# A change to a kernel

A Trainium2 kernel in raw Bass. Each change is traced through the code before it is run; then its result is given, and at the end why.

## The inputs

From the reference program:

~~~python
kernel_name = 'mk_xattn_ffn_d1_seqx_r4_475a6a'
~~~

The reference program's inputs, by name, type and shape:

~~~text
x: float32 [2, 512, 512]
ctx_2048: float32 [2, 1024, 512]
L0_xattn_q_w: float32 [512, 512]
L0_xattn_q_b: float32 [512]
L0_xattn_k_w: float32 [512, 512]
L0_xattn_k_b: float32 [512]
L0_xattn_v_w: float32 [512, 512]
L0_xattn_v_b: float32 [512]
L0_xattn_k_img_w: float32 [512, 512]
L0_xattn_k_img_b: float32 [512]
L0_xattn_v_img_w: float32 [512, 512]
L0_xattn_v_img_b: float32 [512]
L0_xattn_o_w: float32 [512, 512]
L0_xattn_o_b: float32 [512]
L0_xattn_norm_q_w: float32 [512]
L0_xattn_norm_k_w: float32 [512]
L0_xattn_norm_k_img_w: float32 [512]
L0_ffn_in_gamma: float32 [512]
L0_ffn_in_beta: float32 [512]
L0_ffn_agg_w: float32 [512, 512]
L0_ffn_agg_b: float32 [512]
L0_ffn_pn_gamma: float32 [512]
L0_ffn_pn_beta: float32 [512]
L0_ffn_d1_w: float32 [512, 2048]
L0_ffn_d1_b: float32 [2048]
L0_ffn_d2_w: float32 [2048, 512]
L0_ffn_d2_b: float32 [512]
L0_ffn_bc_w: float32 [512, 512]
L0_ffn_bc_b: float32 [512]
L0_ffn_gate_w: float32 [512, 512]
L0_ffn_gate_b: float32 [512]
L0_ffn_out_gamma: float32 [512]
L0_ffn_out_beta: float32 [512]
~~~

## The kernel

This version passes the check below. Parts that the changes do not touch are left out, as marked.

~~~python
from contextlib import ExitStack
import numpy as np
import concourse.bass as bass
from concourse import mybir
F32 = mybir.dt.float32
F32R = mybir.dt.float32r
ALU = mybir.AluOpType
ACT = mybir.ActivationFunctionType
AX = mybir.AxisListType
P = 128
D = 512
KC = D // P
# ... lines 13 to 16 left out
IMG_CHUNK = IMG // P
NH = 16
HD = D // NH
HPG = P // HD
NG = NH // HPG
QH = TOK // 2
NU = 2 * NB * NG
CH = KEYS // P
PAIRS = 6
NP = 4
ORDER = (3, 4, 5, 6, 7, 2, 0, 1)
N_ADDED = 5
HALF_1_DONE = 1 + max(ORDER.index(c) for c in range(4, 8))
NX = 4
XS = 6
MIX_DVE = (7,)
F_AT = (110, 114, 117, 120, 124)
# ... lines 34 to 40 stand in the diff
COLS = ['L0_xattn_q_b', 'L0_xattn_k_b', 'L0_xattn_k_img_b', 'L0_xattn_norm_q_w', 'L0_xattn_norm_k_w',
        'L0_xattn_norm_k_img_w', 'L0_xattn_v_b', 'L0_xattn_v_img_b', 'L0_ffn_in_gamma', 'L0_ffn_in_beta',
        'L0_ffn_pn_gamma', 'L0_ffn_pn_beta']
QB, KB, KIB, NQ, NK, NKI, VB, VIB, ING, INB, PNG, PNB = range(len(COLS))
ROWS = ['L0_xattn_o_b', 'L0_ffn_gate_b', 'L0_ffn_out_gamma', 'L0_ffn_out_beta']
R_O, R_GATE, R_OG, R_OB = range(4)
def make_plan():
    plan = []
    add = lambda *e: plan.append(e)
    def proj(tile, ocs=range(KC)):
        kind = TILES[tile]
        for oc in ocs:
            for piece in range(2 if kind[0] == 'k' and kind[2] == 0 else 1):
                add('proj', tile, oc, piece)
    def v(b, chunks):
        for c in chunks:
            if c == IMG_CHUNK:
# ... lines 58 to 62 left out
    for kc in range(KC):
# ... lines 64 to 136 left out
    before = {0: (('norm', 4, 1), ('load_v', 0), ('load_v', 1)), 1: (('sumsq', 5), ('norm', 4, 2)), 2: (('norm', 4, 3), ('norm', 5, 0)),
              3: (('norm', 5, 1), ('norm', 5, 2)), 4: (('norm', 5, 3), ('load_k', 2, 1), ('load', 2))}
    for c in range(CH):
        v(1, (c,))
        for e in before.get(c, ()):
            add(*e)
        add('S1', KC + c)
        if c == 3:
            add('maxes', 0)
        if c == 4:
            add('shift', 0)
        if c == 5:
            add('spread', 0)
    add('phase2')
    ahead = 8 + LEAD
    extra, post = {}, {}
    def at(step, *e):
        extra.setdefault(step, []).append(e)
        if e[0] == 'ch_stat':
# ... lines 156 to 187 stand in the diff
    s += 4
    at(s, 'ch_spread', 0)
    at(s, 'ch_spread', 1)
    at(s, 'res2')
    at(s, 'f_terms')
    for f in range(5):
        s = F_AT[f]
        for n, e in ((1, ('f_norm', f)), (2, ('f_turn', f)), (3, ('f_gate', f, 0)), (4, ('f_gate', f, 1)),
                     (5, ('f_exp', f)), (6, ('f_sig', f)), (8, ('f_stat2', f)), (9, ('f_out', f))):
            if s + n < 8 * NU - 1:
                older = extra.setdefault(s + n, [])
                older.insert(1 if e == ('f_gate', f, 1) and older[:1] == [('f_gate', f, 0)] else 0, e)
    for k in range(3):
        for n in range(2):
            extra.setdefault(O_AT[k][n], []).insert(0, ('o', k, n))
    assert max(extra) < 8 * NU
    for r in range(8 * NU + 2):
        if r < 8 * NU:
            add('S2', r)
# ... lines 207 to 232 left out
            add('shift', t // 8 - 1)
        if t % 8 == 1 and 8 < t <= 8 * NU + 1:
            add('spread', t // 8 - 1)
        plan += post.get(r, [])
    plan += [('f_norm', 5), ('f_stat2', 3), ('weigh', NU - 1), ('f_gate', 4, 0), ('f_gate', 4, 1), ('f_exp', 4), ('f_sig', 4), ('f_out', 3),
             ('o', 3, 0), ('f_turn', 5), ('x_stat', 6), ('f_stat2', 4), ('x_norm', 6),
             ('o', 3, 1), ('x_stat', 7), ('x_norm', 7), ('f_out', 4),
             ('f_gate', 5, 0), ('f_gate', 5, 1), ('f_turn', 6), ('f_turn', 7), ('f_exp', 5), ('f_sig', 5), ('f_mix', 5), ('f_stat2', 5),
             ('f_gate', 6, 0), ('f_gate', 6, 1), ('f_exp', 6), ('f_out', 5), ('f_sig', 6),
             ('f_gate', 7, 0), ('f_gate', 7, 1), ('f_exp', 7), ('f_mix', 6), ('f_stat2', 6), ('f_sig', 7), ('f_mix', 7),
             ('f_stat2', 7), ('f_out', 6), ('f_out', 7)]
    plan = [e for e in plan if e[0] != 'f_mix' or e[1] in MIX_DVE]
    assert len(plan) == len(set(plan))
    return plan
TILES = [('k', 0, 1), ('k', 0, 0), ('q', 1), ('q', 0), ('k', 1, 0), ('k', 1, 1)]
TILE_TOKENS = (0, 1, 1, 0, 1, 0)
PIECES = [(n, kc) for kc in range(KC) for n in ('c01', 'wk')]
# ... lines 250 to 256 stand in the diff
SHARED_BANK = 7
def build(nc, T, out):
    plan = make_plan()
    jobs = [e for e in plan if e[0] in JOBS and not (e[0] in ('ch_d1', 'ch_d2') and e[2] < KC - 1)
            and not (e[0] == 'f_gate' and e[2] == 0)]
    for n, e in enumerate(plan):
        if e[0] in ('ch_d1', 'ch_d2', 'f_gate') and e[2] == 0:
            end = plan.index((e[0], e[1], 1 if e[0] == 'f_gate' else KC - 1))
            within = [x for x in plan[n:end] if x[0] in JOBS and x[:2] != e[:2]]
            assert not within, within
    job_at = {e: n for n, e in enumerate(jobs)}
    in_plan = {e: n for n, e in enumerate(plan)}
# ... lines 269 to 280 stand in the diff
        kind = TILES[tile]
        if kind[0] == 'q':
            return [('wq', 0, 512, 0, 512, QB, None)]
        if kind[2] == 1:
            return [('wk', 0, 512, 0, 512, KB, NK)]
        return [('wki', 0, IMG + 1, 0, IMG, KIB, NKI), ('wk', IMG - 1, 512, IMG, 512, KB, NK)]
    def unit(u):
        k = u // NG
        return 1 - k // NB, k % NB, u % NG
    def pair_slot(u, j):
        n = 2 * u + j // 2
        return n % PAIRS, j % 2, n // PAIRS
    ctx = ExitStack()
    with ctx:
        base = (nc.sbuf_base + 63) // 64 * 64
        KB_ = 1024
        def sb(name, shape, dt, off):
# ... lines 298 to 355 left out
        th = sb("th", [32, D], F32, o + 2 * KB_)
        hb = sb("hb", [P, D], F32, o + 4 * KB_)
        hT = sb("hT", [P, KC, P], F32, o + 6 * KB_)
# ... lines 359 to 369 left out
        psum = ctx.enter_context(nc.psum_tensor("psum", [P, 8, 512], F32))
        score2 = psum[:, 4:6, :].rearrange("p b n -> p (b n)")
# ... lines 372 to 375 left out
        def sem(name):
            return ctx.enter_context(nc.semaphore(name))
# ... lines 378 to 390 left out
        job_done = sem("job_done")
        emptied_by = {'act': sem("emptied_by_act"), 'dve': sem("emptied_by_dve")}
# ... lines 393 to 408 left out
        pv_done = sem("pv_done")
        pv_emptied = sem("pv_emptied")
        sum_logged = sem("sum_logged")
        rsum_done = sem("rsum_done")
        added_done = sem("added_done")
        attn_mult = sem("attn_mult")
        attn_done = sem("attn_done")
        act_order = sem("act_order")
        dve_order = sem("dve_order")
        pool_order = sem("pool_order")
        qw_ready = sem("qw_ready")
        ones_ready = sem("ones_ready")
        res_loaded, res2_loaded = sem("res_loaded"), sem("res2_loaded")
        res_ready = sem("res_ready")
        late_loaded = {n: sem("loaded_" + n) for n in ('wg', 'd1', 'd2')}
        wo_loaded, w_loaded = sem("wo_loaded"), sem("w_loaded")
        chx_zero = sem("chx_zero")
# ... lines 426 to 431 stand in the diff
        tb_ready = sem("tb_ready")
        f_stats = sem("f_stats")
        f_rstd = sem("f_rstd")
        x2_stats = sem("x2_stats")
        x2_rstd = sem("x2_rstd")
        x2_terms = sem("x2_terms")
        x2n_done, x2n_last = sem("x2n_done"), sem("x2n_last")
        z_exp = sem("z_exp")
        gate_done = sem("gate_done")
        mix_done = sem("mix_done")
        x2b_ready = sem("x2b_ready")
        out_ready = sem("out_ready")
        out_stored = sem("out_stored")
        pieces_before = [sum(len(pieces(t)) for t in range(n)) * KC for n in range(7)]
        def stores_of(tiles):
            return 16 * (4 * tiles // 2)
        def v_stores(slot, chunks):
# ... lines 449 to 451 left out
        def last_job(test):
            return max(n for n, e in enumerate(jobs) if test(e))
# ... lines 454 to 475 left out
        def _(sp):
# ... lines 477 to 495 left out
            for i, n in enumerate(('d2_b', 'agg_b', 'bc_b')):
# ... lines 497 to 510 left out
            def vstore(b, c):
                i = (CH + 1) * b + c
                n = job_at[('vimg', b)] if c == IMG_CHUNK else job_at[('v', b, c - (c > IMG_CHUNK))]
                sp.wait_ge(emptied_by['act'], emptied(n)[1])
                sp.dma_start(vscr[b, c], vbuf[:, i % 4, :]).then_inc(v_stored[i % 4], 16)
            def load_k(u, half):
                _, b, g = unit(u)
# ... lines 518 to 560 left out
            def phase2():
# ... lines 562 to 568 left out
                for f in range(XS):
                    h, b, _ = unit(NG * (f // 2))
                    sp.dma_start(residual(f), T['x'][b, (2 * h + f % 2) * P:(2 * h + f % 2 + 1) * P, :]).then_inc(res_loaded, 16)
                sp.dma_start(wbuf[:], T['wo'].rearrange("(k p) n -> p k n", p=P)).then_inc(wo_loaded, 16)
# ... lines 573 to 584 left out
            def ch_row():
                sp.wait_ge(emptied_by['dve'], emptied(job_at[('o', 1, 1)])[1])
# ... lines 587 to 589 left out
            def f_out(f):
                h, b, _ = unit(NG * (f // 2))
# ... lines 592 to 601 left out
        def _(pe):
            def open_bank(n):
                m = before_in_bank(bank_of[n], n)
                if n >= n_late and bank_of[n] != SHARED_BANK and m <= last_v:
                    pe.wait_ge(max_done, 16 * NU)
                elif m is not None:
                    eng, count = emptied(m)
                    pe.wait_ge(emptied_by[eng], count)
                return psum[:, bank_of[n], :]
            def xT(h, n):
                job = job_at[('xT', h, n)]
                ps = open_bank(job)
# ... lines 614 to 616 left out
                for kc in range(KC):
                    mm = pe.transpose(ps[:, kc * P:(kc + 1) * P], xin[:, 4 * h + n, kc * P:(kc + 1) * P], ident[:, :])
                mm.then_inc(job_done, 1)
            def three_passes(ps, left, right):
                for kc in range(KC):
                    for a, b in ((0, 0), (0, 1), (1, 0)):
                        mm = pe.matmul(ps, left(a, kc), right(b, kc), start=(kc == 0 and a + b == 0), stop=(kc == KC - 1 and a == 1))
                return mm
            def k01(kc):
                pe.wait_ge(lo_done, 2 * kc + 2)
                for oc in range(KC):
                    job = job_at[('proj', 0, oc, 0)]
                    for a, b in ((0, 0), (0, 1), (1, 0)):
                        mm = pe.matmul(psum[:, bank_of[job], :], w_parts['wk'][:, a, kc, oc * P:(oc + 1) * P],
# ... lines 631 to 633 left out
            def proj(tile, oc, piece):
# ... lines 635 to 639 left out
                ps = open_bank(job)
                if oc == 0 and piece == 0:
                    if kind[0] == 'q':
                        pe.wait_ge(emptied_by['dve'], emptied(job_at[('xT', kind[1], 3)])[1])
# ... lines 644 to 648 left out
                three_passes(ps[:, 0:c1 - c0], lambda a, kc: wt[:, a, kc, oc * P:(oc + 1) * P],
                             lambda a, kc: x[:, a, kc, c0:c1]).then_inc(job_done, 1)
            def sumsq(tile):
                ps = open_bank(job_at[('sumsq', tile)])
# ... lines 653 to 655 left out
                pe.matmul(ps, inv_d[:, :].to_broadcast([P, P]), ssum[:, :], start=True, stop=True).then_inc(job_done, 1)
            def v_job(job, b, c, w):
                ps = open_bank(job)
# ... lines 659 to 663 left out
                three_passes(ps, lambda a, kc: x[:, a, kc, t0:t0 + P], lambda a, kc: wt[:, a, kc, :]).then_inc(job_done, 1)
# ... lines 665 to 668 left out
            def bank_before_attention(bank):
                eng, count = emptied(before_in_bank(bank, last_v + 1))
                pe.wait_ge(emptied_by[eng], count)
            def S1(t):
# ... lines 673 to 679 left out
                for qt in range(2):
# ... lines 681 to 685 left out
                    pe.matmul(psum[:, n % 3, :], qst[0:96, slot, jj, qt * P:(qt + 1) * P],
                              kst[0:96, slot, jj, half * 512:(half + 1) * 512], start=True, stop=True).then_inc(s1_done, 1)
            def S2(r):
# ... lines 689 to 697 left out
                for j in range(HPG):
                    slot, jj, _ = pair_slot(u, j)
# ... lines 700 to 705 left out
            def PV(r):
                u, c = r // 8, r % 8
                if c == 0:
                    pe.wait_ge(v_loaded[u % 2], 16 * (u // 2 + 1))
                    if u == 0:
                        bank_before_attention(PV_BANK)
                        bank_before_attention(SUM_BANK)
                    else:
                        pe.wait_ge(pv_emptied, u)
                pe.wait_ge(exp2_done, 2 * (r + 1))
                k = ORDER[c]
                for vc, st in ((k + 1, 1),) if k > IMG_CHUNK else ((3, 1), (2, 0)) if k == IMG_CHUNK else ((k, 0),):
                    for j in range(HPG):
                        mm = pe.matmul(psum[32 * j:32 * j + 32, PV_BANK, st * QH:(st + 1) * QH], vring[:, u % 2, vc, 32 * j:32 * j + 32],
                                       prob[:, r % NP, j * QH:(j + 1) * QH], start=(vc in (ORDER[0] + 1, 2)), stop=(vc in (3, ORDER[-1])))
                def add_sum(kind, source, st, first, last):
                    for j in range(HPG):
                        mm = pe.matmul(psum[32 * j:32 * j + 32, SUM_BANK, st * QH:(st + 1) * QH], ones[:, kind, :],
                                       source[:, j * QH:(j + 1) * QH], start=first, stop=last)
                    return mm
# ... lines 726 to 731 stand in the diff
                    add_sum(0, added, 1, False, True)
                    add_sum(1, prob[:, (r - 1) % NP, :], 0, True, False)
                    mm = add_sum(0, prob[:, r % NP, :], 0, False, False)
                elif c == N_ADDED + 2:
                    mm = add_sum(0, prob[:, r % NP, :], 0, False, True)
                mm.then_inc(pv_done, 1)
            def shift(u):
                ps = open_bank(job_at[('shift', u)])
                pe.wait_ge(negm_done, u + 1)
                for qt in range(2):
                    mm = pe.matmul(ps[96:96 + 4 * HPG, qt * P:(qt + 1) * P], negm[:, u % 2, qt], ident[:, :], start=True, stop=True)
                mm.then_inc(job_done, 1)
            def o(k, n):
                ps = open_bank(job_at[('o', k, n)])
                pe.wait_ge(attn_done, NG * (k + 1))
                if k == 0:
                    pe.wait_ge(wo_loaded, 16)
                elif n == 0 and k >= 2:
                    pe.wait_ge(w_loaded, 16 * (2 * k - 2))
                for g in range(NG):
                    mm = pe.matmul(ps, attT[:, g, n * P:(n + 1) * P], wbuf[:, g, :], start=(g == 0), stop=(g == NG - 1))
                mm.then_inc(job_done, 1)
            def ch_turn(i):
                ps = open_bank(job_at[('ch_turn', i)])
                src = chx
                if i == 1 + K_STEPS:
                    pe.wait_ge(emptied_by['dve'], emptied(job_at[('ch_sum', K_STEPS - 1)])[1])
                    src = th
                else:
                    pe.wait_ge(ch_norm, i + 2)
                for kc in range(KC):
                    mm = pe.transpose(ps[:, kc * 32:(kc + 1) * 32], src[:, kc * P:(kc + 1) * P], ident[0:32, 0:32])
                mm.then_inc(job_done, 1)
            def thin(ps, w):
                for kc in range(KC):
                    for j in range(4):
# ... lines 768 to 781 stand in the diff
                    mm = pe.matmul(ps[32 * j:32 * j + 32, :], tT[:, kc, :], d1[:, kc, 512 * j:512 * (j + 1)],
                                   start=(kc == 0), stop=(kc == KC - 1))
                if kc == KC - 1:
                    mm.then_inc(job_done, 1)
            def ch_hT(k):
                ps = open_bank(job_at[('ch_hT', k)])
                pe.wait_ge(gelu_done, k + 1)
                for m in range(4):
                    mm = pe.transpose(ps[:, m * P:(m + 1) * P], hb[:, m * P:(m + 1) * P], ident[:, :])
                mm.then_inc(job_done, 1)
            def ch_d2(k, j):
# ... lines 793 to 798 stand in the diff
                    mm = pe.matmul(ps[32 * m:32 * m + 32, :], hT[:, m, 32 * j:32 * j + 32], d2[:, 4 * j + m, :],
                                   start=(j == 0), stop=(j == 3))
                if j == KC - 1:
# ... lines 802 to 807 stand in the diff
                ps = open_bank(job_at[('ch_bc',)])
                pe.wait_ge(w_loaded, 16 * 3)
                thin(ps, wbuf)
            def ch_spread(b):
                ps = open_bank(job_at[('ch_spread', b)])
                pe.wait_ge(emptied_by['dve'], emptied(job_at[('ch_bc',)])[1])
                pe.matmul(ps, ident[0:32, b:b + 1].to_broadcast([32, P]), chx[:, :], start=True, stop=True).then_inc(job_done, 1)
            def f_turn(f):
                ps = open_bank(job_at[('f_turn', f)])
                pe.wait_ge(*x2n_of(f))
                for kc in range(KC):
                    mm = pe.transpose(ps[:, kc * P:(kc + 1) * P], x2n[:, f % NX, kc * P:(kc + 1) * P], ident[:, :])
                mm.then_inc(job_done, 1)
            def f_gate(f, half):
                ps = psum[:, bank_of[job_at[('f_gate', f, 1)]], :]
                if half == 0:
                    open_bank(job_at[('f_gate', f, 1)])
                    pe.wait_ge(emptied_by['act'], emptied(job_at[('f_turn', f)])[1])
                    if f == 0:
                        pe.wait_ge(late_loaded['wg'], 16)
                for kc in (2 * half, 2 * half + 1):
                    mm = pe.matmul(ps, xTt[:, f % 2, kc, :], wg[:, kc, :], start=(kc == 0), stop=(kc == KC - 1))
                if half == 1:
                    mm.then_inc(job_done, 1)
            steps = {'k01': k01, 'xT': xT, 'proj': proj, 'sumsq': sumsq, 'v': v, 'vimg': vimg, 'S1': S1, 'S2': S2, 'PV': PV,
                     'shift': shift, 'o': o, 'ch_turn': ch_turn, 'ch_agg': ch_agg, 'ch_d1': ch_d1, 'ch_hT': ch_hT,
                     'ch_d2': ch_d2, 'ch_sum': ch_sum, 'ch_bc': ch_bc, 'ch_spread': ch_spread, 'f_turn': f_turn,
# ... lines 835 to 839 left out
        def _(act):
# ... lines 841 to 854 left out
            def split(i):
                src, hi, _, loaded = split_parts(i)
# ... lines 857 to 863 left out
            def xT(h, n):
                job = job_at[('xT', h, n)]
                act.wait_ge(job_done, job + 1)
                src = psum[:, bank_of[job], :].rearrange("p (k n) -> p k n", k=KC)
                act.wait_ge(job_done, job_at[('v', 0, CH - 1 if h == 0 else 3)] + 1)
                act.copy(token_parts[h][:, 0, :, n * P:(n + 1) * P], src).then_inc(xhi_done, 1)
            def proj(tile, oc, piece):
                _, c0, _, k0, k1, bias, _ = pieces(tile)[piece]
# ... lines 872 to 880 left out
                src = psum[:, bank_of[job], k0 - c0:k1 - c0]
                b = colp[:, bias, oc:oc + 1]
                act.activation(raw4[:, tile % 2, oc, k0:k1], src, ACT.Identity, bias=b)
                act.activation(sq4[:, oc, k0:k1], src, ACT.Square, bias=b).then_inc(emptied_by['act'], 1)
            def sumsq(tile):
# ... lines 886 to 890 left out
                n = emptied(job)[1]
                act.activation(r, psum[:, bank_of[job], :], ACT.Ln, bias=epsf[:, 0:1]).then_inc(emptied_by['act'], 1)
                act.wait_ge(emptied_by['act'], n)
                act.activation(r, r, ACT.Exp, scale=-0.5).then_inc(rms_done, 1)
            def fill_vbuf(i, job, scale):
# ... lines 896 to 898 left out
                act.activation(vbuf[:, i % 4, :], psum[:, bank_of[job], :], ACT.Copy, scale=scale).then_inc(emptied_by['act'], 1)
# ... lines 900 to 903 left out
            def S2(r):
# ... lines 905 to 913 left out
            def attn(u):
                act.wait_ge(pv_done, 8 * (u + 1))
                if u > 0:
                    act.wait_ge(attn_done, u)
                act.copy(pvc[:].rearrange("p s n -> p (s n)"), psum[:, PV_BANK, :]).then_inc(pv_emptied, 1)
                sums = psum[:, SUM_BANK, :]
                act.activation(sums, sums, ACT.Ln).then_inc(sum_logged, 1)
                act.wait_ge(sum_logged, u + 1)
                act.activation(sums, sums, ACT.Exp, scale=-1.0).then_inc(rsum_done, 1)
            def shift(u):
                job = job_at[('shift', u)]
                act.wait_ge(job_done, job + 1)
                rows_of = slice(96, 96 + 4 * HPG)
                act.copy(crow[rows_of, 0, :], psum[rows_of, bank_of[job], 0:QH]).then_inc(shift_high, 1)
            def spread(u):
                slot = pair_slot(u, 0)[0]
                rows_of = slice(96, 96 + 4 * HPG)
                act.wait_ge(shift_low, u + 1)
                act.copy(qst[rows_of, slot:slot + 2].rearrange("p a b n -> p (a b) n"),
                         crow[rows_of, 1, :].rearrange("p (o n) -> p o n", o=1).to_broadcast([4 * HPG, 4, QH])).then_inc(shift_written, 1)
# ... lines 934 to 939 stand in the diff
                act.preload_act_table_set("natural_log_exp_and_others")
            def f_terms():
                act.wait_ge(x2_stats, XS)
                rstd(xterms[:, 0, 0:XS], mv[:, 0:XS, 1], epsln[:, 0:1]).then_inc(x2_rstd, 1)
            def x_stat(f):
                act.wait_ge(x2_stats, f + 1)
                rstd(xterms[:, 0, f:f + 1], mv[:, f, 1:2], epsln[:, 0:1]).then_inc(x2_rstd, 1)
            def f_norm(f):
                act.wait_ge(x2_terms, 1)
                if f >= NX:
                    act.wait_ge(mix_done, f - NX + 1)
                act.activation(x2n[:, f % NX, :], residual(f), ACT.Identity, bias=xterms[:, 1, f:f + 1], scale=xterms[:, 0, f:f + 1])\
                   .then_inc(x2n_done, 1)
            def f_turn(f):
                job = job_at[('f_turn', f)]
                act.wait_ge(job_done, job + 1)
                act.copy(xTt[:, f % 2].rearrange("p k n -> p (k n)"), psum[:, bank_of[job], :]).then_inc(emptied_by['act'], 1)
            def f_exp(f):
                z = zt[:, f % NX, :]
                act.wait_ge(emptied_by['dve'], emptied(job_at[('f_gate', f, 1)])[1])
                act.activation(z, z, ACT.Exp, scale=-1.0).then_inc(z_exp, 1)
            def f_sig(f):
                z = zt[:, f % NX, :]
                act.wait_ge(z_exp, f + 1)
                link(act.activation(z, z, ACT.Ln, bias=1.0))
                act.activation(z, z, ACT.Exp, scale=-1.0).then_inc(gate_done, 1)
            def f_stat2(f):
                act.wait_ge(f_stats, f + 1)
                rstd(frs[:, f % 2:f % 2 + 1], fmv[:, f % 2, 1:2], epsf[:, 0:1]).then_inc(f_rstd, 1)
# ... lines 969 to 975 stand in the diff
                if e[0] in steps:
                    steps[e[0]](*e[1:])
        @block.vector
        def _(dve):
            links = [0]
            def link(ins):
                links[0] += 1
                ins.then_inc(dve_order, 1)
                dve.wait_ge(dve_order, links[0])
            dve.memset(epsln[:, :], EPS_LN)
            dve.memset(negt[:], 3e38)
            dve.memset(mask[:, 0:1], 0.0)
            dve.memset(mask[:, 1:2], 1.0)
            dve.memset(ones[:, 0, :], 1.0)
            dve.memset(ones[:, 1, :], 0.0)
            link(dve.memset(ones[:, 2, :], 1.0))
            dve.memset(mask[0:1, 0:1], 1.0)
# ... lines 993 to 1004 left out
            def split(i):
                src, hi, lo, _ = split_parts(i)
# ... lines 1007 to 1024 left out
            def xT(h, n):
                job = job_at[('xT', h, n)]
                dve.wait_ge(xhi_done, 4 * (1 - h) + n + 1)
                src = psum[:, bank_of[job], :].rearrange("p (k n) -> p k n", k=KC)
                dst = token_parts[h]
                cols = slice(n * P, (n + 1) * P)
                dve.tensor_tensor(dst[:, 1, :, cols], src, dst[:, 0, :, cols], ALU.subtract).then_inc(emptied_by['dve'], 1)
            def norm(tile, oc):
# ... lines 1033 to 1035 left out
                for _, _, _, k0, k1, _, w in pieces(tile):
# ... lines 1037 to 1043 left out
            def S1(t):
# ... lines 1045 to 1048 left out
                for qt in range(2):
                    n = 2 * t + qt
                    dve.wait_ge(s1_done, n + 1)
                    if half == 0:
                        dve.tensor_reduce(negt[:, u % 2, qt, 0, j:j + 1], psum[:, n % 3, 0:IMG], AX.X, ALU.max, negate=True)
                    k0 = IMG if half == 0 else 0
                    dve.tensor_reduce(negt[:, u % 2, qt, half, HPG + j:HPG + j + 1], psum[:, n % 3, k0:512], AX.X, ALU.max, negate=True)\
# ... lines 1056 to 1062 left out
            def weigh(u):
# ... lines 1064 to 1068 left out
                first, second = psum[:, SUM_BANK, 0:QH], psum[:, SUM_BANK, QH:2 * QH]
# ... lines 1070 to 1072 left out
                dve.scalar_tensor_tensor(attT[:, g, :], first, vbias[:, g:g + 1], pvc[:, 1, :], ALU.add, ALU.add)\
                   .then_inc(attn_done, 1)
            def shift(u):
# ... lines 1076 to 1078 left out
                dve.wait_ge(shift_high, u + 1)
                rows_of = slice(96, 96 + 4 * HPG)
                dve.scalar_tensor_tensor(crow[rows_of, 1, :], crow[rows_of, 0, :], lows[rows_of, 0:1],
                                         psum[rows_of, bank_of[job], 0:QH], ALU.mult, ALU.add).then_inc(emptied_by['dve'], 1)
                dve.wait_ge(emptied_by['dve'], emptied(job)[1])
                dve.engine_nop().then_inc(shift_low, 1)
            def o(k, n):
                job = job_at[('o', k, n)]
                f = 2 * k + n
                dve.wait_ge(res_ready, f + 1)
                dve.wait_ge(job_done, job + 1)
                dve.tensor_tensor(residual(f), psum[:, bank_of[job], :], residual(f), ALU.add).then_inc(emptied_by['dve'], 1)
                dve.wait_ge(emptied_by['dve'], emptied(job)[1])
                stats(residual(f), bst[:, f, :], mv[:, f, :]).then_inc(x2_stats, 1)
            def ch_stat(i):
                if i == 0:
                    dve.wait_ge(row_loaded, 32)
# ... lines 1096 to 1105 stand in the diff
                dve.tensor_scalar(chx[:, :], chx[:, :] if i < 2 else raw_row(i), cmv[0:32, 0:1], crs[0:32, 0:1], ALU.subtract, ALU.mult)\
# ... lines 1107 to 1112 stand in the diff
                dve.wait_ge(job_done, job + 1)
                for kc in range(KC):
                    src = psum[:, bank_of[job], kc * 32:(kc + 1) * 32]
                    if i == 1 + K_STEPS:
                        ins = dve.tensor_copy(tT[:, kc, :], src)
                    else:
                        ga, be = (ING, INB) if i == 0 else (PNG, PNB)
                        ins = dve.tensor_scalar(tT[:, kc, :], src, colp[:, ga, kc:kc + 1], colp[:, be, kc:kc + 1], ALU.mult, ALU.add)
                ins.then_inc(emptied_by['dve'], 1)
            def gather(dst, bank, row):
                for j in range(4):
# ... lines 1124 to 1131 stand in the diff
                if kc < KC - 1:
                    return
                job = job_at[('ch_d1', k, KC - 1)]
                dve.wait_ge(job_done, job + 1)
# ... lines 1136 to 1151 stand in the diff
                dve.wait_ge(job_done, job + 1)
                if k < K_STEPS - 1:
                    link(dve.tensor_tensor(raw_row(3 + k), raw_row(3 + k), th[:, :], ALU.add))
                else:
                    dve.tensor_tensor(th[:, :], psum[0:32, bank_of[job], :], th[:, :], ALU.add).then_inc(emptied_by['dve'], 1)
            def ch_bc():
                job = job_at[('ch_bc',)]
                dve.wait_ge(job_done, job + 1)
                gather(chx, bank_of[job], 64).then_inc(emptied_by['dve'], 1)
            def ch_spread(b):
                job = job_at[('ch_spread', b)]
                dve.wait_ge(job_done, job + 1)
                dve.tensor_copy((bcb0, bcb1)[b][:, :], psum[:, bank_of[job], :]).then_inc(emptied_by['dve'], 1)
            def f_terms():
                tiles = slice(0, XS)
                dve.wait_ge(x2_rstd, 1)
                dve.scalar_tensor_tensor(xterms[:, 1, tiles], mv[:, tiles, 0], -1.0, xterms[:, 0, tiles], ALU.mult, ALU.mult).then_inc(x2_terms, 1)
            def f_gate(f, half):
# ... lines 1170 to 1176 left out
                gate = psum[:, bank_of[job], :]
                link(dve.tensor_tensor(gate, gate, rows[:, R_GATE, :], ALU.add))
                dve.tensor_scalar(z, gate, -41.0, None, ALU.max).then_inc(emptied_by['dve'], 1)
# ... lines 1180 to 1184 left out
            def f_mix(f):
                h, b, _ = unit(NG * (f // 2))
                z = zt[:, f % NX, :]
                dve.wait_ge(gate_done, f + 1)
                dve.wait_ge(*x2n_of(f))
                link(dve.tensor_tensor(z, z, (bcb0, bcb1)[b][:, :], ALU.mult))
                link(dve.tensor_tensor(z, z, x2n[:, f % NX, :], ALU.add))
            def f_stat2(f):
                if f not in MIX_DVE:
                    dve.wait_ge(mix_done, f + 1 - sum(m < f for m in MIX_DVE))
                stats(zt[:, f % NX, :], fst[:, f % 2, :], fmv[:, f % 2, :]).then_inc(f_stats, 1)
            def f_out(f):
                z = zt[:, f % NX, :]
                dve.wait_ge(f_stats, f + 1)
                link(dve.scalar_tensor_tensor(z, z, fmv[:, f % 2, 0:1], rows[:, R_OG, :], ALU.subtract, ALU.mult))
                dve.wait_ge(f_rstd, f + 1)
                dve.wait_ge(x2b_ready, f + 1)
# ... lines 1202 to 1208 stand in the diff
                if e[0] in steps:
                    steps[e[0]](*e[1:])
        @block.gpsimd
        def _(pool):
            links = [0]
            def link(ins):
                links[0] += 1
                ins.then_inc(pool_order, 1)
                pool.wait_ge(pool_order, links[0])
            for dst, src in ((colp[:], T['cols']), (lows[:, :], T['lows']), (ident[:, :], T['ident'])):
                pool.dma_start(dst, src).then_inc(const_loaded, 16)
            pool.dma_start(iscr, T['ind']).then_inc(ind_copied, 16)
            def sumsq(tile):
                for oc in range(1, KC):
                    pool.wait_ge(emptied_by['act'], emptied(job_at[('proj', tile, oc, len(pieces(tile)) - 1)])[1])
                    if oc == 1 and tile >= 1:
                        pool.wait_ge(job_done, job_at[('sumsq', tile - 1)] + 1)
# ... lines 1226 to 1229 left out
            def load_res(f):
                h, b, _ = unit(NG * (f // 2))
                pool.dma_start(residual(f), T['x'][b, (2 * h + f % 2) * P:(2 * h + f % 2 + 1) * P, :]).then_inc(res2_loaded, 16)
            def add_o_bias(f):
                pool.tensor_tensor(residual(f), residual(f), rows[:, R_O, :], ALU.add).then_inc(res_ready, 1)
            def ch_hT(k):
                if k == K_STEPS - 1:
                    pool.wait_ge(job_done, job_at[('ch_d1', k, KC - 1)] + 1)
                    for f in range(XS, 8):
                        load_res(f)
            def ch_sum(k):
                if k == K_STEPS - 1:
                    pool.wait_ge(job_done, job_at[('ch_d2', k, KC - 1)] + 1)
                    pool.dma_start(wg[:], T['wg'].rearrange("(k p) n -> p k n", p=P)).then_inc(late_loaded['wg'], 16)
            def res2():
                load_w(4)
                pool.wait_ge(res2_loaded, 16 * (8 - XS))
# ... lines 1247 to 1253 stand in the diff
                if (k, n) == (1, 0):
                    load_w(1)
                elif (k, n) == (2, 1):
                    load_w(3)
            def PV(r):
                u, c = r // 8, r % 8
                if not 1 <= c < N_ADDED:
                    return
                pool.wait_ge(exp2_done, 2 * (r + 1))
                if c == 1:
                    if u >= 1:
                        pool.wait_ge(pv_done, 8 * u)
                    pool.tensor_tensor(added[:, :], prob[:, (r - 1) % NP, :], prob[:, r % NP, :], ALU.add).then_inc(added_done, 1)
                else:
                    pool.wait_ge(added_done, (N_ADDED - 1) * u + c - 1)
                    pool.tensor_tensor(added[:, :], added[:, :], prob[:, r % NP, :], ALU.add).then_inc(added_done, 1)
            def bias(f):
                if f == 0:
                    pool.wait_ge(res_loaded, 16 * XS)
                    pool.wait_ge(rows_loaded, 16 * n_rows)
                add_o_bias(f)
            def late(i):
                if i == 2:
                    pool.wait_ge(max_done, 24)
                    pool.wait_ge(job_done, job_at[('sumsq', 5)] + 1)
                    pool.memset(chx[:, :], 0.0).then_inc(chx_zero, 1)
                elif i < 7:
                    kc = i - 3
                    pool.dma_start(d1[:, kc, :], T['d1'][kc * P:(kc + 1) * P, :]).then_inc(late_loaded['d1'], 16)
                else:
                    c = 4 * (i - 7)
                    pool.dma_start(d2[:, c:c + 4, :], T['d2'][c * P:(c + 4) * P, :].rearrange("(k p) n -> p k n", p=P))\
                        .then_inc(late_loaded['d2'], 16)
# ... lines 1287 to 1293 stand in the diff
                    load_w(2)
            def f_norm(f):
                pool.wait_ge(*x2n_of(f))
                pool.tensor_tensor(residual(f), residual(f), rows[:, R_OB, :], ALU.add).then_inc(x2b_ready, 1)
            def f_sig(f):
                if f in MIX_DVE:
                    return
                h, b, _ = unit(NG * (f // 2))
                z = zt[:, f % NX, :]
                pool.wait_ge(gate_done, f + 1)
                if f < 2:
                    pool.wait_ge(emptied_by['dve'], emptied(job_at[('ch_spread', 1)])[1])
                link(pool.tensor_tensor(z, z, (bcb0, bcb1)[b][:, :], ALU.mult))
                pool.tensor_tensor(z, z, x2n[:, f % NX, :], ALU.add).then_inc(mix_done, 1)
            steps = {'sumsq': sumsq, 'late': late, 'bias': bias, 'ch_hT': ch_hT, 'ch_sum': ch_sum, 'res2': res2, 'ch_d1': ch_d1, 'ch_ln': ch_ln, 'o': o, 'PV': PV, 'f_norm': f_norm,
                     'f_sig': f_sig, 'x_norm': f_norm}
            for e in plan:
                if e[0] in steps:
                    steps[e[0]](*e[1:])
def kernel(**inputs):
# ... lines 1314 to 1324 left out
    host = {
# ... lines 1326 to 1328 left out
        'wv': get('L0_xattn_v_w').T, 'wvi': get('L0_xattn_v_img_w').T, 'wo': get('L0_xattn_o_w').T,
        'wg': get('L0_ffn_gate_w'), 'agg': get('L0_ffn_agg_w'), 'bc': get('L0_ffn_bc_w'),
# ... lines 1331 to 1344 left out
~~~

## The check

Each version is built for the chip and then run in the instruction-level simulator with its race detector on. The run must end, and the outputs must be finite and agree with the reference within bounds. A version can fail by a data race, a semaphore race, a deadlock, NaN or inf, wrong values, a read of memory that it has not written, or a refusal by the build. The simulator fills memory that was never written with NaN and refuses most reads of bytes that still belong to an earlier tile.

## Change 1, to the kernel above

~~~diff
--- before.py
+++ after.py
@@ -34,7 +34,7 @@
 LEAD = 4
 HID = 2048
 K_STEPS = 4
-O_AT = ((34, 35), (67, 66), (100, 102))
+O_AT = ((34, 35), (67, 66), (98, 102))
 EPS_LN = 1e-5
 EPS = 1e-6
 SCALE = 1.0 / float(np.sqrt(np.float32(HD)))
@@ -156,32 +156,32 @@
             post.setdefault(step, []).append(('ch_rstd', e[1]))
     def behind(step, *e):
         post.setdefault(step, []).append(e)
+    def summed(step, *e):
+        behind(step, *e)
+        behind(step, 'ch_stat', e[1] + 3 if e[0] == 'ch_sum' else 2)
+        behind(step, 'ch_rstd', e[1] + 3 if e[0] == 'ch_sum' else 2)
     at(67, 'ch_row')
     at(69, 'ch_stat', 0)
     at(70, 'ch_ln', 0)
     at(70, 'ch_stat', 1)
     at(71, 'ch_ln', 1)
     at(72, 'ch_turn', 0)
-    at(73, 'ch_agg')
-    at(73, 'ch_stat', 2)
-    at(74, 'ch_ln', 2)
-    at(75, 'ch_turn', 1)
-    for kc in range(KC):
-        behind(75, 'ch_d1', 0, kc)
     for k in range(K_STEPS):
         s = 8 * (9 + k)
-        if k > 0:
-            at(s + 2, 'ch_ln', 2 + k)
-            behind(s + 2, 'ch_turn', 1 + k)
-            for kc in range(KC):
-                at(s + 3, 'ch_d1', k, kc)
+        if k == 0:
+            summed(s + 1, 'ch_agg', 0)
+        behind(s + 2, 'ch_ln', 2 + k)
+        behind(s + 3, 'ch_turn', 1 + k)
+        for kc in range(KC):
+            behind(s + 4, 'ch_d1', k, kc)
         at(s + 6, 'ch_gelu', k)
         at(s + 7, 'ch_hT', k)
         for m in range(KC):
             at(s + 8, 'ch_d2', k, m)
-        at(s + 9, 'ch_sum', k)
         if k < K_STEPS - 1:
-            at(s + 9, 'ch_stat', 3 + k)
+            summed(s + 9, 'ch_sum', k)
+        else:
+            behind(s + 9, 'ch_sum', k)
     s = 8 * (9 + K_STEPS) + 2
     at(s, 'ch_turn', 1 + K_STEPS)
     at(s + 1, 'ch_bc')
@@ -250,7 +250,7 @@
 SPLITS = [n for n, kc in PIECES] + ['c00', 'wki', 'wvi', 'wv', 'wq', 'c10', 'c11a', 'c11b']
 SPLIT_OF = {n: i for i, n in enumerate(SPLITS)}
 JOBS = {'xT': 'dve', 'proj': 'act', 'sumsq': 'act', 'v': 'act', 'vimg': 'act', 'shift': 'dve', 'o': 'dve',
-        'ch_turn': 'dve', 'ch_agg': 'dve', 'ch_d1': 'dve', 'ch_hT': 'dve', 'ch_d2': 'dve', 'ch_sum': 'dve',
+        'ch_turn': 'dve', 'ch_agg': 'dve', 'ch_d1': 'dve', 'ch_hT': 'act', 'ch_d2': 'act', 'ch_sum': 'dve',
         'ch_bc': 'dve', 'ch_spread': 'dve', 'f_turn': 'act', 'f_gate': 'dve'}
 PV_BANK = 3
 SUM_BANK = 6
@@ -269,12 +269,17 @@
     last_v = job_at[('v', 1, CH - 1)]
     n_s1 = sum(in_plan[e] < in_plan[('S1', 0)] for e in jobs)
     bank_of = [n % 8 if n < n_s1 else SHARED_BANK if n > last_v or e[0] == 'shift' else 3 + (n - n_s1) % 4 for n, e in enumerate(jobs)]
+    for n, e in enumerate(jobs):
+        if e[0] == 'ch_d1':
+            bank_of[n] = SUM_BANK
     n_late = next(n for n, e in enumerate(jobs) if in_plan[e] > in_plan[('S1', 8 * NU - 1)] and e[0].startswith('f_'))
     for n in range(n_late, len(jobs)):
         bank_of[n] = (SHARED_BANK, 0, 1, 2)[(n - n_late) % 4]
     def emptied(n):
         eng = JOBS[jobs[n][0]]
         return eng, sum(JOBS[e[0]] == eng for e in jobs[:n + 1])
+    def raw_row_job(i):
+        return job_at[('ch_agg', 0) if i == 2 else ('ch_sum', i - 3)]
     def before_in_bank(bank, n):
         return max((m for m in range(n) if bank_of[m] == bank), default=None)
     def pieces(tile):
@@ -426,6 +431,7 @@
         row_loaded = sem("row_loaded")
         ch_stats = sem("ch_stats")
         ch_rstd = sem("ch_rstd")
+        th_copied = sem("th_copied")
         ch_norm = sem("ch_norm")
         gelu_in = sem("gelu_in")
         gelu_done = sem("gelu_done")
@@ -726,6 +732,8 @@
                 if c == N_ADDED:
                     if u > 0:
                         pe.wait_ge(attn_done, u)
+                    if 9 <= u < 9 + K_STEPS:
+                        pe.wait_ge(gelu_in, u - 8)
                     mm = add_sum(2, prob[:, r % NP, :], 1, True, False)
                 elif c == N_ADDED + 1:
                     pe.wait_ge(added_done, (N_ADDED - 1) * (u + 1))
@@ -768,14 +776,16 @@
                         mm = pe.matmul(ps[32 * j:32 * j + 32, 0:P], tT[:, kc, :], w[:, kc, j * P:(j + 1) * P],
                                        start=(kc == 0), stop=(kc == KC - 1))
                 mm.then_inc(job_done, 1)
-            def ch_agg():
-                ps = open_bank(job_at[('ch_agg',)])
+            def ch_agg(_):
+                ps = open_bank(job_at[('ch_agg', 0)])
                 pe.wait_ge(w_loaded, 16)
                 thin(ps, wbuf)
             def ch_d1(k, kc):
-                ps = psum[:, SHARED_BANK, :]
+                ps = psum[:, SUM_BANK, :]
                 if kc == 0:
                     open_bank(job_at[('ch_d1', k, KC - 1)])
+                    pe.wait_ge(attn_done, 9 + k)
+                    pe.wait_ge(emptied_by['dve'], emptied(job_at[('ch_turn', 1 + k)])[1])
                     if k == 0:
                         pe.wait_ge(late_loaded['d1'], 64)
                 for j in range(4):
@@ -793,6 +803,7 @@
                 ps = psum[:, SHARED_BANK, :]
                 if j == 0:
                     open_bank(job_at[('ch_d2', k, KC - 1)])
+                    pe.wait_ge(emptied_by['act'], emptied(job_at[('ch_hT', k)])[1])
                     if k == 0:
                         pe.wait_ge(late_loaded['d2'], 64)
                 for m in range(4):
@@ -802,6 +813,7 @@
                     mm.then_inc(job_done, 1)
             def ch_sum(k):
                 ps = open_bank(job_at[('ch_sum', k)])
+                pe.wait_ge(emptied_by['act'], emptied(job_at[('ch_d2', k, KC - 1)])[1])
                 pe.wait_ge(rows_loaded, 16 * n_rows)
                 pe.matmul(ps[0:32, :], sel[:, :], hb[:, :], start=True, stop=True).then_inc(job_done, 1)
             def ch_bc():
@@ -934,6 +946,18 @@
             def ch_rstd_of(i):
                 act.wait_ge(ch_stats, i + 1)
                 rstd(crs[0:32, :], cmv[0:32, 1:2], (epsln if i == 0 else epsf)[0:32, 0:1]).then_inc(ch_rstd, 1)
+                if i >= 2:
+                    act.copy(th[:, :], psum[0:32, bank_of[raw_row_job(i)], :]).then_inc(th_copied, 1)
+            def ch_hT(k):
+                job = job_at[('ch_hT', k)]
+                act.wait_ge(job_done, job + 1)
+                act.copy(hT[:].rearrange("p k n -> p (k n)"), psum[:, bank_of[job], :]).then_inc(emptied_by['act'], 1)
+            def ch_d2(k, j):
+                if j < KC - 1:
+                    return
+                job = job_at[('ch_d2', k, KC - 1)]
+                act.wait_ge(job_done, job + 1)
+                act.copy(hb[:, :], psum[:, bank_of[job], :]).then_inc(emptied_by['act'], 1)
             def ch_gelu(k):
                 act.wait_ge(gelu_in, k + 1)
                 act.activation(hb[:, :], hb[:, :], ACT.Gelu).then_inc(gelu_done, 1)
@@ -969,7 +993,7 @@
             act.preload_act_table_set("natural_log_exp_and_others")
             act.wait_ge(ones_ready, 1)
             steps = {'late_ctx': late_ctx, 'split': split, 'xstat': xstat, 'xT': xT, 'proj': proj, 'sumsq': sumsq, 'v': v, 'vimg': vimg, 'attn': attn,
-                     'S2': S2, 'ch_rstd': ch_rstd_of, 'ch_gelu': ch_gelu, 'f_terms': f_terms, 'f_norm': f_norm, 'f_turn': f_turn,
+                     'S2': S2, 'ch_rstd': ch_rstd_of, 'ch_gelu': ch_gelu, 'ch_hT': ch_hT, 'ch_d2': ch_d2, 'f_terms': f_terms, 'f_norm': f_norm, 'f_turn': f_turn,
                      'f_exp': f_exp, 'f_sig': f_sig, 'f_stat2': f_stat2, 'x_stat': x_stat,
                      'shift': shift, 'spread': spread}
             for e in plan:
@@ -1096,10 +1120,8 @@
                 elif i == 1:
                     dve.wait_ge(ch_norm, 1)
                 stats(chx[:, :] if i < 2 else raw_row(i), cst[0:32, :], cmv[0:32, :]).then_inc(ch_stats, 1)
-                if i >= 2:
-                    dve.tensor_copy(th[:, :], raw_row(i))
             def raw_row(i):
-                return psum[0:32, bank_of[job_at[('ch_agg',) if i == 2 else ('ch_sum', i - 3)]], :]
+                return psum[0:32, bank_of[raw_row_job(i)], :]
             def ch_ln(i):
                 dve.wait_ge(ch_stats, i + 1)
                 dve.wait_ge(ch_rstd, i + 1)
@@ -1107,6 +1129,7 @@
                    .then_inc(ch_norm, 1)
                 if i >= 2:
                     dve.wait_ge(ch_norm, i + 1)
+                    dve.wait_ge(th_copied, i - 1)
                     dve.engine_nop().then_inc(emptied_by['dve'], 1)
             def ch_turn(i):
                 job = job_at[('ch_turn', i)]
@@ -1124,8 +1147,8 @@
                     cols = slice(j * P, (j + 1) * P)
                     ins = dve.tensor_tensor(dst[:, cols], psum[32 * j:32 * j + 32, bank, 0:P], chrow[row:row + 32, cols], ALU.add)
                 return ins
-            def ch_agg():
-                job = job_at[('ch_agg',)]
+            def ch_agg(_):
+                job = job_at[('ch_agg', 0)]
                 dve.wait_ge(job_done, job + 1)
                 link(gather(raw_row(2), bank_of[job], 32))
             def ch_d1(k, kc):
@@ -1136,16 +1159,6 @@
                 dve.tensor_tensor(hb[:, :], psum[:, bank_of[job], :], d1b[:, :], ALU.add).then_inc(gelu_in, 1)
                 dve.wait_ge(gelu_in, k + 1)
                 dve.engine_nop().then_inc(emptied_by['dve'], 1)
-            def ch_hT(k):
-                job = job_at[('ch_hT', k)]
-                dve.wait_ge(job_done, job + 1)
-                dve.tensor_copy(hT[:].rearrange("p k n -> p (k n)"), psum[:, bank_of[job], :]).then_inc(emptied_by['dve'], 1)
-            def ch_d2(k, j):
-                if j < KC - 1:
-                    return
-                job = job_at[('ch_d2', k, KC - 1)]
-                dve.wait_ge(job_done, job + 1)
-                dve.tensor_copy(hb[:, :], psum[:, bank_of[job], :]).then_inc(emptied_by['dve'], 1)
             def ch_sum(k):
                 job = job_at[('ch_sum', k)]
                 dve.wait_ge(tb_ready, k + 1)
@@ -1202,7 +1215,7 @@
                 dve.scalar_tensor_tensor(residual(f), z, frs[:, f % 2:f % 2 + 1], residual(f), ALU.mult, ALU.add).then_inc(out_ready, 1)
             steps = {'consts': consts, 'split': split, 'xstat': xstat, 'xnorm': xnorm, 'xT': xT, 'norm': norm, 'S1': S1, 'maxes': maxes, 'weigh': weigh,
                      'shift': shift, 'o': o, 'ch_stat': ch_stat, 'ch_ln': ch_ln, 'ch_turn': ch_turn, 'ch_agg': ch_agg,
-                     'ch_d1': ch_d1, 'ch_hT': ch_hT, 'ch_d2': ch_d2, 'ch_sum': ch_sum, 'ch_bc': ch_bc,
+                     'ch_d1': ch_d1, 'ch_sum': ch_sum, 'ch_bc': ch_bc,
                      'ch_spread': ch_spread, 'f_terms': f_terms, 'f_gate': f_gate,
                      'f_stat2': f_stat2, 'f_out': f_out, 'x_norm': x_norm, 'f_mix': f_mix}
             for e in plan:
@@ -1247,7 +1260,7 @@
                 for f in range(XS, 8):
                     add_o_bias(f)
             def load_w(i):
-                name, reader = (None, ('agg', ('o', 1, 0)), ('wo', ('ch_agg',)), ('bc', ('o', 2, 1)), ('wo', ('ch_bc',)))[i]
+                name, reader = (None, ('agg', ('o', 1, 0)), ('wo', ('ch_agg', 0)), ('bc', ('o', 2, 1)), ('wo', ('ch_bc',)))[i]
                 pool.wait_ge(job_done, job_at[reader] + 1)
                 pool.dma_start(wbuf[:], T[name].rearrange("(k p) n -> p k n", p=P)).then_inc(w_loaded, 16)
             def o(k, n):
@@ -1287,7 +1300,7 @@
             def ch_d1(k, kc):
                 if kc > 0:
                     return
-                pool.wait_ge(ch_norm, 3 + k)
+                pool.wait_ge(th_copied, k + 1)
                 pool.tensor_tensor(th[:, :], th[:, :], chrow[0:32, :], ALU.add).then_inc(tb_ready, 1)
             def ch_ln(i):
                 if i == 2:
~~~

### Trace

**Step 1. The diff in order.**
- `O_AT[2][0]` goes from 100 to 98.
- A new helper `summed` puts `ch_agg`/`ch_sum`, `ch_stat` and `ch_rstd` into `post`. `ch_ln`, `ch_turn` and `ch_d1` also go to `post`, at s+2, s+3 and s+4. `ch_gelu`, `ch_hT` and `ch_d2` stay in `extra`.
- `JOBS` gives `ch_hT` and `ch_d2` to ACT.
- `ch_d1` moves to `SUM_BANK` (6). `raw_row_job` and the key `('ch_agg', 0)` are new.
- New semaphore `th_copied`.
- PE gains waits: `gelu_in` at c = 5 of units 9 to 12; `attn_done` and the `ch_turn` emptying in `ch_d1`; ACT emptyings in `ch_d2` and `ch_sum`.
- ACT copies `th` from PSUM, then takes over the `hT` and `hb` copies. DVE loses these three copies.
- DVE `ch_ln` waits `th_copied` before its nop.
- Pool `ch_d1` waits `th_copied` instead of `ch_norm`. `load_w` takes the new key.

**Step 2. Plan around the chain, k = 0.** With s = 72: extra 72 `ch_turn 0`; post 73 `ch_agg 0, ch_stat 2, ch_rstd 2`; post 74 `ch_ln 2`; post 75 `ch_turn 1`; post 76 four `ch_d1`; extra 78 `ch_gelu`; extra 79 `ch_hT`; extra 80 four `ch_d2`; post 81 `ch_sum 0, ch_stat 3, ch_rstd 3`. The four `ch_d1` entries are adjacent, so `assert not within` holds for them. All names are unique.

**Step 3. Does the sum bank survive `ch_d1`?** `ch_d1` at post 76 overwrites all 512 columns of bank 6. PE first waits `attn_done, 9 + k`, so units 0 to 8 have been weighed for k = 0. Unit 9 first touches the bank at c == 5, after `pe.wait_ge(gelu_in, u - 8)`, which is `gelu_in >= 1`, signalled by DVE's read of the bank. For k = 3 it is unit 12 and `gelu_in >= 4`. The exact PV lag is in left-out lines, but PV(77) cannot precede `exp2_done` for r = 77, which belongs after step 76. Contents are guarded.

**Step 4. Is `weigh(8)` ahead of DVE's `ch_d1` wait?** Its placement is left out. `o(1,1)` at 66 needs `attn_done` 8 and has a DVE wait there, so in the passing plan `weigh(7)` must stand no later than 66. By the period of 8, `weigh(8)` stands by 74, before 76. That inference supports no cycle here.

**Step 5. `th`, `hT`, `hb`.** ACT writes `th` after `ch_stats, i + 1`. For i = 3, DVE's `link(... th ...)` in `ch_sum` finished before `stats`, so the old `th` was read. Pool then waits `th_copied, k + 1`: k = 0 takes i = 2's increment, k = 2 takes i = 4's. `hT` is written after job `ch_hT`, which PE issues after the previous `ch_d2`; matmuls complete in program order, so old reads are over. `hb` is written by ACT after job `ch_d2`, later than the transposes that read it, and PE `ch_sum` waits for that ACT emptying. DVE's next `hb` write follows a `ch_d1` job later than that `ch_sum`. These orders are complete.

**Step 6. Two engines on the raw row.** ACT does `rstd(...).then_inc(ch_rstd, 1)` and then `act.copy(th[:, :], psum[0:32, ...])`. DVE `ch_ln` waits only `ch_stats, i + 1` and `ch_rstd, i + 1` before its `tensor_scalar` reads the same 32 partitions of bank 7; `th_copied` is awaited afterwards. Can the two reads overlap? Nothing printed separates them. The Trainium skill's PSUM page counts ScalarE and VectorE reads of one bank and quadrant together as a collision. Both only read, so whether this simulator flags the pair is not shown. It remains a possible fault.

**Step 7. The shared bank while a raw row is live.** A raw row occupies bank 7 from `ch_agg`/`ch_sum` until `ch_ln`, where `dve.engine_nop().then_inc(emptied_by['dve'], 1)` supplies the emptying for `raw_row_job`. Any bank-7 job placed between the two entries would stop PE in `open_bank`. The windows are post 73 to post 74, post 81 to 82, post 89 to 90, and post 97 to 98. Does an `extra` entry at 74, 82, 90 or 98 open bank 7? The chain's own extras lie at s+6, s+7 and s+8, outside. `shift` belongs where `t % 8` is 0; with `ahead` = 12 that suggests r % 8 = 4, also outside. `O_AT` gives 34, 35, 67, 66, 98 and 102. The value 98 falls inside.

**Step 8. Order at step 98.** For k = 2, s = 88 and `summed(s + 9, ...)` puts `ch_sum 2, ch_stat 5, ch_rstd 5` in post 97. For k = 3, s = 96 and `behind(s + 2, 'ch_ln', 5)` puts it in post 98. `extra[98]` receives `('o', 2, 0)`. The emission of `extra` is in left-out lines, but `plan += post.get(r, [])` ends the loop body, so extras of 98 lie between posts 97 and 98. The order is `ch_sum 2`, `ch_stat 5`, `ch_rstd 5`, `o 2 0`, `ch_ln 5`.

**Step 9. PE at `o(2,0)`.** The job is after `last_v` and before `n_late`, so its bank is 7. `before_in_bank(7, n)` finds `ch_sum 2`. `JOBS['ch_sum']` is 'dve', so `open_bank` waits `emptied_by['dve']` at the count that includes `ch_sum 2`. The bypass through `max_done` needs `n >= n_late` and does not apply. PE issues no `o(2,0)` matmul until then.

**Step 10. DVE at the same place.** After `ch_sum(2)`, whose k < 3 branch only links the addition and gives no emptying, and `ch_stat(5)`, DVE reaches `o(2,0)`: `dve.wait_ge(job_done, job + 1)`. That needs PE's job. The missing increment is the nop in `ch_ln(5)`, behind this wait in the same program. `weigh` or other DVE entries nearby do not increment `emptied_by['dve']` for it. PE waits for DVE and DVE waits for PE.

**Step 11. Can another engine break the cycle?** ACT finishes `ch_rstd(5)` and `th_copied`, but increments only `emptied_by['act']`. Pool increments neither semaphore. The old step 100 lay after `ch_ln 5`, so that cycle was absent before.

**Step 12. Remaining places.** `load_w(2)` in pool `ch_ln(2)` follows job `ch_agg`, so `w_loaded` reaches 32 for `o(2,0)`. The ACT copies write fp32 SBUF from PSUM, which is legal.

**Step 13. Weighing.** The circular wait at step 98 holds on every schedule. The unordered pair of reads in step 6 would come earlier in time, but its reporting depends on the detector counting two reads. The forecast is that PE and DVE stop at `o(2,0)` and the version fails as a deadlock.

Verdict before the run: it deadlocks (chance of passing: 4 in 100).

### Result

The version failed with a data race.

~~~text
PsumBankConflict: PSUM bank conflict (core 0): DVE READ(psum) and the earlier Activation READ(psum) both use PSUM bank 7, partitions 0-31, and nothing orders them: the earlier instruction is Activation instruction #330 and engine DVE is only synchronized with Activation instructions through #329.
Prior Instruction I-4994 : ACT TensorCopy out=[dt.float32@th_110_set:[[512, 32], [1, 512]]] in=[dt.float32@psum_set+3584:[[4096, 32], [1, 512]]]  update:S[th_copied]++1
Current Instruction I-6432 : DVE TensorScalarPtr wait:S[ch_rstd]>=3 out=[dt.float32@chx_109_set:[[512, 32], [1, 512]]] in=[dt.float32@psum_set+3584:[[4096, 32], [1, 512]], dt.float32@cmv_71_set:[[2, 32], [1, 1]], dt.float32@crs_72_set:[[1, 32], [1, 1]]] op0=AluOpType.subtract reverse0=False op1=AluOpType.mult reverse1=False apply_transpose=False is_tensor_scalar_addr=False is_scalar_tensor_tensor=False is_tensor_tensor_scan=False negate_second_output=False  update:S[ch_norm]++1
~~~

## Trying a fix

Step 6 found it: Activation #330, the `th_copied` copy, and DVE's `ch_ln(2)`, awaiting `ch_rstd` >= 3, share bank 7, partitions 0-31. DVE must await `th_copied` before reading. Steps 8 to 10 found a second fault, the circular wait at 98; `o(2,0)` returns to 100.

~~~diff
--- before.py
+++ after.py
@@ -35,5 +35,5 @@
 HID = 2048
 K_STEPS = 4
-O_AT = ((34, 35), (67, 66), (98, 102))
+O_AT = ((34, 35), (67, 66), (100, 102))
 EPS_LN = 1e-5
 EPS = 1e-6
@@ -1126,9 +1126,10 @@
                 dve.wait_ge(ch_stats, i + 1)
                 dve.wait_ge(ch_rstd, i + 1)
+                if i >= 2:
+                    dve.wait_ge(th_copied, i - 1)
                 dve.tensor_scalar(chx[:, :], chx[:, :] if i < 2 else raw_row(i), cmv[0:32, 0:1], crs[0:32, 0:1], ALU.subtract, ALU.mult)\
                    .then_inc(ch_norm, 1)
                 if i >= 2:
                     dve.wait_ge(ch_norm, i + 1)
-                    dve.wait_ge(th_copied, i - 1)
                     dve.engine_nop().then_inc(emptied_by['dve'], 1)
             def ch_turn(i):
~~~

For i = 2 to 5 the counts are 1 to 4, and the copy needs only `ch_stats`, so the earlier wait adds no cycle. The nop still follows both reads. At 100, `o(2,0)` follows `ch_ln 5` and `ch_turn 4`, whose emptyings come first. The remaining risk is an ordering fault that the early stop hid, in left-out lines or around bank 6; a pass is likely. Chance of passing: 85 in 100.

The patched version passed the check.

The run confirms that both edits together pass; no chip ran them, and it did not test `O_AT` alone. Awaiting `th_copied` before the read cures the reported fault, giving up the overlap of the two reads. The return to 100 gives up the change's move of `o(2,0)`. The forecast's "the copy needs only `ch_stats`" is too narrow: the copy also follows `rstd` and ACT's earlier instructions.

## Why change 1 failed

The rule is in the message and on the Trainium skill's page "PSUM — Partial Sum Buffer": two engines on one bank and quadrant at once collide, reads against reads included.

In the kernel before the change, DVE made the `th` copy itself, so ACT never read the raw row.

A chip would be harmed whenever the reads overlap: the page gives `PSUM_COLLISION`, status 1004, and mostly wrong data for colliding readers.

The trace in hindsight. Step 6 found the exact pair and then weakened it: "Both only read, so whether this simulator flags the pair is not shown." The run reports such a pair as a data race, and the PSUM page cited in that same step includes reads against reads.

Step 13 then ranked it below the circular wait, as depending on the detector, and forecast a deadlock. The pair is unordered in every schedule, and it is met first at post 73 and post 74, long before step 98.

Steps 8 to 10 name a second fault, the circular wait at `o(2,0)`. By the printed code it is likely real: the emptying of `ch_sum 2` comes from the nop in `ch_ln(5)`, in post 98, behind extra 98. No run shows it alone. The patched version does not have it, since `O_AT` 100 places `o(2,0)` after that `ch_ln`.

To carry over. When a PSUM read moves to another engine, check that each other engine's access to that bank and quadrant is ordered before or after it, even when both sides only read. Where the other access comes later, its wait must cover the moved read itself; a wait for an earlier instruction on that queue is not enough.
